# A change to a kernel

A Trainium2 kernel in Tile for eight cores. Each change is traced through the code before it is run; then its result is given, and at the end why.

## The inputs

From the reference program:

~~~python
kernel_name = 'mk_xattn_ffn_d1_seqx_r4_ec5ece'
~~~

The reference program's inputs, by name, type and shape, before any split over the cores:

~~~text
x: bfloat16 [8, 512, 256]
ctx_1024: bfloat16 [8, 1601, 256]
L0_xattn_Wq: bfloat16 [256, 256]
L0_xattn_bq: bfloat16 [256]
L0_xattn_Wk: bfloat16 [256, 256]
L0_xattn_bk: bfloat16 [256]
L0_xattn_Wv: bfloat16 [256, 256]
L0_xattn_bv: bfloat16 [256]
L0_xattn_Wo: bfloat16 [256, 256]
L0_xattn_bo: bfloat16 [256]
L0_ffn_w_gate: bfloat16 [704, 256]
L0_ffn_w_up: bfloat16 [704, 256]
L0_ffn_w_down: bfloat16 [256, 704]
~~~

## The kernel

This version passes the check below.

~~~python
from contextlib import ExitStack
import concourse.bass as bass
from concourse import mybir
from concourse.masks import make_identity
F32 = mybir.dt.float32
BF = mybir.dt.bfloat16
I32 = mybir.dt.int32
ALU = mybir.AluOpType
ACTF = mybir.ActivationFunctionType
AX = mybir.AxisListType
ALL = ("core_a", "core_b", "hbm")
B, S, D, SK, H, HD, FI = 8, 512, 256, 1601, 16, 16, 704
NT = 13
HORD = (0, 2, 4, 6, 1, 3, 5, 7)
GROUPS = [list(range(8))]
BIG = float(2**22)
SHRINK = 1.0 + 2.0**-20
def input_shard_spec():
    return {
        "x": (ALL, None, None),
        "ctx_1024": (ALL, None, None),
        "L0_ffn_w_gate": (ALL, None),
        "L0_ffn_w_up": (ALL, None),
        "L0_ffn_w_down": (ALL, None),
    }
def kernel(tc, ins, outs):
    nc = tc.nc
    with tc.sbuf_pool(name="const", bufs=1) as cp, tc.sbuf_pool(
        name="work", bufs=3
    ) as wp, tc.sbuf_pool(name="single", bufs=1) as lp, tc.sbuf_pool(name="pt", bufs=5) as ptp, tc.psum_pool(
        name="psM", bufs=1
    ) as psM, tc.tile_pool(
        name="dr", bufs=1, space=bass.MemoryType.DRAM
    ) as dp:
        _kernel(tc, nc, ins, outs, cp, lp, wp, ptp, psM, dp)
def _kernel(tc, nc, ins, outs, cp, lp, wp, ptp, psM, dp):
    x_d, ctx_d, out_d = ins["x"], ins["ctx_1024"], outs[0]
    ET = mybir.EngineType
    every = {ET.PE, ET.Activation, ET.DVE, ET.Pool}
    es = ExitStack()
    es.enter_context(tc.manual_schedule(engines=every))
    V, A, G, T = nc.vector, nc.scalar, nc.gpsimd, nc.tensor
    xs = cp.tile([128, 4, D], BF, name="xs")
    xsrc = x_d[0].rearrange("(t p) d -> p t d", p=128)
    wnat = {k: cp.tile([128, 2, D], BF, name="n" + k) for k in ("Wq", "Wk", "Wv", "Wo")}
    cx = cp.tile([128, 12, D], BF, name="cx")
    cxl = cp.tile([65, D], BF, name="cxl")
    csrc = ctx_d[0, 0:1536].rearrange("(p t) d -> p t d", t=12)
    bcol = cp.tile([128, 4, 2], BF, name="bcol")
    bo_b = cp.tile([128, D], BF, name="bo_b")
    wsh = cp.tile([128, 3, 11, 16], BF, name="wsh")
    def wload(eng, k):
        eng.dma_start(out=wnat[k][:], in_=ins["L0_xattn_" + k][:, :].rearrange("(b p) d -> p b d", p=128))
    def bload(i, k):
        nc.sync.dma_start(
            out=bcol[:, i], in_=ins["L0_xattn_" + k][:].rearrange("(b p) -> p b", p=128), allow_slow_non_contiguous=True
        )
    nc.sync.dma_start(out=xs[:, 0:2], in_=xsrc[:, 0:2])
    wload(A, "Wk")
    nc.sync.dma_start(out=cx[:, 0:4], in_=csrc[:, 0:4])
    wload(nc.sync, "Wq")
    bload(0, "bq")
    bload(1, "bk")
    wload(nc.sync, "Wv")
    nc.sync.dma_start(out=cx[:, 4:8], in_=csrc[:, 4:8])
    nc.sync.dma_start(out=cx[:, 8:12], in_=csrc[:, 8:12])
    nc.sync.dma_start(out=cxl[:], in_=ctx_d[0, 1536:1601])
    nc.sync.dma_start(out=xs[:, 2:4], in_=xsrc[:, 2:4])
    for i, k in enumerate(("w_gate", "w_up", "w_down")):
        nc.sync.dma_start(
            out=wsh[:, i], in_=ins["L0_ffn_" + k][:, :].flatten().rearrange("(p n c) -> p n c", p=128, c=16)
        )
    wload(nc.sync, "Wo")
    bload(2, "bv")
    nc.sync.dma_start(out=bo_b[:], in_=ins["L0_xattn_bo"][:].unsqueeze(0).to_broadcast([128, D]))
    warm = cp.tile([128, 1], F32, name="warm")
    mhalf = cp.tile([128, 4], F32, name="mhalf")
    G.memset(mhalf[:], -0.5)
    pows = cp.tile([128, 2], F32, name="pows")
    facs = cp.tile([128, 2], F32, name="facs")
    for tl, v0, v1 in ((pows, -0.5, 0.5), (facs, -1.0 / 6.0, -SHRINK)):
        G.memset(tl[:, 0:1], v0)
        G.memset(tl[:, 1:2], v1)
    A.activation(out=warm[:], in_=mhalf[:, 0:1], func=ACTF.Exp)
    ident = cp.tile([128, 128], BF, name="ident")
    make_identity(nc, ident[:])
    pi = cp.tile([128, 1], I32, name="pi")
    G.iota(pi[:], pattern=[[0, 1]], base=0, channel_multiplier=1)
    vaug = cp.tile([128, NT, H, HD + 1], BF, name="vaug")
    V.tensor_scalar(out=pi[:], in0=pi[:], scalar1=16, scalar2=4, op0=ALU.bitwise_and, op1=ALU.logical_shift_right)
    msk = cp.tile([128, 2], F32, name="msk")
    V.tensor_copy(out=msk[:, 1:2], in_=pi[:])
    V.tensor_scalar(out=msk[:, 0:1], in0=msk[:, 1:2], scalar1=-1.0, scalar2=1.0, op0=ALU.mult, op1=ALU.add)
    bcf = cp.tile([128, 2, 2], F32, name="bcf")
    bqm = cp.tile([128, 2, 2], F32, name="bqm")
    def rstd(mv, n):
        ve = wp.tile([128, 2], F32, name="ve", tag="ve")
        r = wp.tile([128, 2], F32, name="rs", tag="rs")
        G.tensor_scalar(out=ve[:, :n], in0=mv[:, :n, 1], scalar1=1e-5, scalar2=1.0, op0=ALU.add, op1=ALU.mult)
        G.tensor_tensor(out=r[:, :n], in0=ve[:, :n], in1=mhalf[:, :n], op=ALU.pow)
        return r
    xn = cp.tile([128, 4, D], BF, name="xn")
    def ln1(t0):
        st = wp.tile([128, 2, 6], F32, name="st", tag="st")
        mv = wp.tile([128, 2, 2], F32, name="mv", tag="mv")
        for t in range(2):
            V.bn_stats(out=st[:, t], in_=xs[:, t0 + t])
        for t in range(2):
            V.bn_aggr(out=mv[:, t], in_=st[:, t])
        r1 = rstd(mv, 2)
        yield
        for t in range(2):
            V.tensor_scalar(
                out=xn[:, t0 + t], in0=xs[:, t0 + t], scalar1=mv[:, t, 0:1], scalar2=r1[:, t : t + 1], op0=ALU.subtract, op1=ALU.mult
            )
    def act_copy(out, in_):
        A.activation(out=out, in_=in_, func=ACTF.Copy)
    def dve_copy(out, in_):
        V.tensor_copy(out=out, in_=in_)
    wT = {k: cp.tile([128, 2, D], BF, name="T" + k) for k in wnat}
    xnT = cp.tile([128, 2, S], BF, name="xnT")
    qz = cp.tile([128, 2, 2, S], BF, name="qz")
    cT = cp.tile([128, 2, SK], BF, name="cT")
    kT = cp.tile([128, 2, SK], BF, name="kT")
    def m_tile(shape, dt, name):
        return psM.tile(shape, dt, name=name, tag="m")
    def wtrans(k, pt, copy):
        ps = pt([128, 2, 256], BF, "wtp")
        for ki in range(2):
            for ob in range(2):
                T.transpose(out=ps[:, ki, ob * 128 : ob * 128 + 128], in_=wnat[k][:, ob, ki * 128 : ki * 128 + 128], identity=ident[:])
        copy(wT[k][:], ps[:])
    def xtrans(t0, pt, copy):
        ps = pt([128, 2, 256], BF, "xtp")
        for ki in range(2):
            for t in range(2):
                T.transpose(out=ps[:, ki, t * 128 : t * 128 + 128], in_=xn[:, t0 + t, ki * 128 : ki * 128 + 128], identity=ident[:])
        copy(xnT[:, :, t0 * 128 : t0 * 128 + 256], ps[:])
    def qproj(b, q0, pt, split):
        ps = pt([128, 256], F32, "qps")
        for ki in range(2):
            T.matmul(ps[:], lhsT=wT["Wq"][:, ki, b * 128 : b * 128 + 128], rhs=xnT[:, ki, q0 : q0 + 256], start=ki == 0, stop=ki == 1)
        V.tensor_scalar(out=qz[:, b, 0, q0 : q0 + 256], in0=ps[:], scalar1=bcf[:, 0, b : b + 1], scalar2=msk[:, 0:1], op0=ALU.add, op1=ALU.mult)
        if split:
            A.activation(out=qz[:, b, 1, q0 : q0 + 256], in_=ps[:], func=ACTF.Identity, scale=msk[:, 1:2], bias=bqm[:, b, 1:2])
        else:
            V.tensor_scalar(out=qz[:, b, 1, q0 : q0 + 256], in0=ps[:], scalar1=bcf[:, 0, b : b + 1], scalar2=msk[:, 1:2], op0=ALU.add, op1=ALU.mult)
    def ctrans(c, pt, copies):
        n = 512 if c < 3 else 65
        o = c * 512
        ps = pt([128, 2, 512], BF, "ctp")
        for ki in range(2):
            for j in range(4 if c < 3 else 1):
                src = cx[:, 4 * c + j] if c < 3 else cxl[:]
                m = 128 if c < 3 else 65
                T.transpose(out=ps[:, ki, j * 128 : j * 128 + m], in_=src[:, ki * 128 : ki * 128 + 128], identity=ident[:m, :m])
        if len(copies) == 1:
            copies[0](cT[:, :, o : o + n], ps[:, :, :n])
        else:
            for ki in range(2):
                copies[ki](cT[:, ki, o : o + n], ps[:, ki, :n])
    def kproj(c, b, pt, act):
        n = 512 if c < 3 else 65
        o = c * 512
        ps = pt([128, 512], F32, "kps")
        for ki in range(2):
            T.matmul(ps[:, :n], lhsT=wT["Wk"][:, ki, b * 128 : b * 128 + 128], rhs=cT[:, ki, o : o + n], start=ki == 0, stop=ki == 1)
        if act:
            A.activation(out=kT[:, b, o : o + n], in_=ps[:, :n], func=ACTF.Identity, bias=bcf[:, 1, b : b + 1])
        else:
            V.tensor_scalar(out=kT[:, b, o : o + n], in0=ps[:, :n], scalar1=bcf[:, 1, b : b + 1], scalar2=None, op0=ALU.add)
    def vproj(t0, pt, copy):
        nj, m = (2, 128) if t0 < 12 else (1, 65)
        ps = pt([128, 2, H, HD], F32, "vps")
        for j in range(nj):
            kk = (t0 + j) * 128
            for ki in range(2):
                T.matmul(ps[:m, j], lhsT=cT[:, ki, kk : kk + m], rhs=wT["Wv"][:, ki], start=ki == 0, stop=ki == 1)
        copy(vaug[:m, t0 : t0 + nj, :, :HD], ps[:m, :nj])
    with tc.psum_pool(name="psP", bufs=6) as psP:
        def p_tile(shape, dt, name):
            return psP.tile(shape, dt, name=name, tag="p")
        ln = ln1(0)
        next(ln)
        G.memset(vaug[:, :, :, HD : HD + 1], 1.0)
        wtrans("Wk", p_tile, act_copy)
        ctrans(0, p_tile, (act_copy, dve_copy))
        wtrans("Wq", p_tile, act_copy)
        for _ in ln:
            pass
        V.tensor_copy(out=bcf[:], in_=bcol[:, 0:2])
        V.tensor_tensor(out=bqm[:], in0=bcf[:, 0].unsqueeze(2).to_broadcast([128, 2, 2]), in1=msk[:].unsqueeze(1).to_broadcast([128, 2, 2]), op=ALU.mult)
        kproj(0, 0, p_tile, True)
        xtrans(0, p_tile, dve_copy)
        qproj(0, 0, p_tile, True)
        wtrans("Wv", p_tile, dve_copy)
    def quant_steps(src, dst, nb, floor, tag, wp=wp):
        P = 128
        am = wp.tile([P, nb], F32, name="am", tag="am" + tag)
        sc = wp.tile([P, nb], F32, name="sc", tag="sc" + tag)
        rs = wp.tile([P, nb], F32, name="rq", tag="rq" + tag)
        t = wp.tile([P, nb, 16], F32, name="qt", tag="qt" + tag)
        M = wp.tile([P, nb, 16], F32, name="qM", tag="qM" + tag)
        V.tensor_reduce(out=am[:], in_=src, axis=AX.X, op=ALU.max, apply_absolute_value=True)
        V.tensor_scalar(out=sc[:], in0=am[:], scalar1=1.0 / 6.0, scalar2=floor, op0=ALU.mult, op1=ALU.max)
        V.tensor_scalar(out=rs[:], in0=sc[:], scalar1=SHRINK, scalar2=None, op0=ALU.mult)
        yield
        V.reciprocal(out=rs[:], in_=rs[:])
        V.tensor_tensor(out=t[:], in0=src, in1=rs[:].unsqueeze(2).to_broadcast([P, nb, 16]), op=ALU.mult)
        yield
        V.tensor_scalar(out=M[:].bitcast(I32), in0=t[:].bitcast(I32), scalar1=0x7FFFFFFF, scalar2=None, op0=ALU.bitwise_and)
        V.tensor_scalar(out=M[:], in0=M[:], scalar1=1.0, scalar2=BIG, op0=ALU.max, op1=ALU.mult)
        G.tensor_tensor(out=t[:], in0=t[:], in1=M[:], op=ALU.add)
        G.tensor_tensor(out=t[:], in0=t[:], in1=M[:], op=ALU.subtract)
        G.tensor_tensor(out=dst, in0=t[:], in1=sc[:].unsqueeze(2).to_broadcast([P, nb, 16]), op=ALU.mult)
    def quant(*args):
        for _ in quant_steps(*args):
            pass
    gT = cp.tile([128, 2, 2, FI], BF, name="gT")
    dT = cp.tile([128, 6, D], BF, name="dT")
    gn = [cp.tile([128, 6, D], BF, name="gn%d" % k) for k in range(2)]
    dn = cp.tile([128, 2, FI], BF, name="dn")
    wq_s = cp.tile([128, 528], BF, name="wq_s")
    def weights_gather():
        wall = cp.tile([128, 8, 528], BF, name="wall")
        with tc.collective(replica_groups=GROUPS, shared_outs=[wall[:]], sems=1) as cc:
            inc = cc.remote_dma_broadcast_einops(wall[:], wq_s[:], remote_sem=cc.sems[0], repeat="R p f -> S p R f")
            cc.wait_inc(cc.sems[0], inc, acquire=[wall[:]])
        wd = dp.tile([3, 8, 128, 176], BF, name="wd")
        for k in range(3):
            nc.sync.dma_start(out=wd[k].rearrange("r p f -> p r f"), in_=wall[:, :, k * 176 : k * 176 + 176])
        wfl = wd[:].rearrange("k r p f -> k (r p f)")
        for k in range(2):
            gsrc = wfl[k].rearrange("(o d) -> o d", d=D)
            nc.sync.dma_start(out=gn[k][:, 0:5], in_=gsrc[0:640].rearrange("(t p) d -> p t d", p=128))
            nc.sync.dma_start(out=gn[k][0:64, 5], in_=gsrc[640:704])
        nc.sync.dma_start(out=dn[:], in_=wfl[2].rearrange("(b p i) -> p b i", b=2, p=128))
    def gtrans(k, ki, hh):
        ps = m_tile([128, 384], BF, "gtp")
        n = 384 if hh == 0 else 320
        for t in range(3):
            m = min(128, n - t * 128)
            T.transpose(out=ps[:, t * 128 : t * 128 + m], in_=gn[k][:m, 3 * hh + t, ki * 128 : ki * 128 + 128], identity=ident[:m, :m])
        V.tensor_copy(out=gT[:, ki, k, 384 * hh : 384 * hh + n], in_=ps[:, :n])
    def dtrans(hh):
        ps = m_tile([128, 2, D], BF, "dtp")
        for j in range(2):
            t = 2 * hh + j
            m = 128 if t < 5 else 64
            for b in range(2):
                T.transpose(out=ps[:m, j, b * 128 : b * 128 + 128], in_=dn[:, b, t * 128 : t * 128 + m], identity=ident[:])
        if hh < 2:
            V.tensor_copy(out=dT[:, 2 * hh : 2 * hh + 2], in_=ps[:])
        else:
            V.tensor_copy(out=dT[:, 4], in_=ps[:, 0])
            V.tensor_copy(out=dT[:64, 5], in_=ps[:64, 1])
    crow = cp.tile([128, D], F32, name="crow_sb")
    xr = cp.tile([128, 4, D], F32, name="xr")
    def const_row():
        ps = m_tile([128, D], F32, "crow")
        for ki in range(2):
            T.matmul(ps[:], lhsT=bcol[:, 2, ki : ki + 1].to_broadcast([128, 128]), rhs=wT["Wo"][:, ki], start=ki == 0, stop=ki == 1)
        V.tensor_tensor(out=crow[:], in0=ps[:], in1=bo_b[:], op=ALU.add)
        for t in range(4):
            G.tensor_tensor(out=xr[:, t], in0=xs[:, t], in1=crow[:], op=ALU.add)
    def rest():
        mt, dc = m_tile, dve_copy
        vproj(0, mt, dc)
        yield
        vproj(2, mt, dc)
        yield
        wqs = quant_steps(wsh[:].rearrange("p k n c -> p (k n) c"), wq_s[:].rearrange("p (n c) -> p n c", c=16), 33, 1e-12, "w", lp)
        for c in (1, 2, 3):
            ctrans(c, mt, (dc,))
            yield
            kproj(c, 0, mt, False)
            if c == 1:
                next(wqs)
            yield
            vproj(4 * c, mt, dc)
            if c == 1:
                next(wqs)
            yield
            if c < 3:
                vproj(4 * c + 2, mt, dc)
                if c == 1:
                    for _ in wqs:
                        pass
                    weights_gather()
                yield
        qproj(1, 0, mt, False)
        yield
        ln = ln1(2)
        next(ln)
        for c in range(4):
            kproj(c, 1, mt, False)
            if c == 2:
                for _ in ln:
                    pass
            yield
        xtrans(2, mt, dc)
        yield
        qproj(0, 256, mt, False)
        yield
        qproj(1, 256, mt, False)
        yield
        wtrans("Wo", mt, dc)
        yield
        const_row()
        yield
        for k in range(2):
            for ki in range(2):
                gtrans(k, ki, 0)
                yield
                gtrans(k, ki, 1)
                yield
        for hh in range(3):
            dtrans(hh)
            yield
    def gather(qt, y):
        ev = cp.tile([128, 8, D], BF, name="every%d" % qt)
        with tc.collective(replica_groups=GROUPS, shared_outs=[ev[:]], sems=1) as cc:
            inc = cc.remote_dma_broadcast_einops(ev[:], y[:], remote_sem=cc.sems[0], repeat="R p f -> S p R f")
            cc.wait_inc(cc.sems[0], inc, acquire=[ev[:]])
        nc.sync.dma_start(out=out_d[:, qt * 128 : qt * 128 + 128, :].rearrange("r p d -> p r d"), in_=ev[:])
    def ffn(qt, O):
        def transp(src, nblk, name):
            ps = m_tile([128, nblk, 128], BF, name + "p")
            o = wp.tile([128, nblk, 128], BF, name=name, tag=name)
            for i in range(nblk):
                w = min(128, src.shape[1] - i * 128)
                T.transpose(out=ps[:w, i], in_=src[:, i * 128 : i * 128 + w], identity=ident[:])
                if w < 128:
                    V.tensor_copy(out=o[:, :i], in_=ps[:, :i])
                    V.tensor_copy(out=o[:w, i], in_=ps[:w, i])
                    return o
            V.tensor_copy(out=o[:], in_=ps[:])
            return o
        oT = transp(O, 2, "oT")
        yield
        ps = m_tile([128, D], F32, "aps")
        for ki in range(2):
            T.matmul(ps[:], lhsT=oT[:, ki], rhs=wT["Wo"][:, ki], start=ki == 0, stop=ki == 1)
        x2 = wp.tile([128, D], F32, name="x2", tag="x2")
        V.tensor_tensor(out=x2[:], in0=ps[:], in1=xr[:, qt], op=ALU.add)
        st = wp.tile([128, 6], F32, name="st2", tag="st2")
        mv = wp.tile([128, 1, 2], F32, name="mv2", tag="mv2")
        V.bn_stats(out=st[:], in_=x2[:])
        V.bn_aggr(out=mv[:, 0], in_=st[:])
        r = rstd(mv, 1)
        yield
        xm = wp.tile([128, 16, 16], F32, name="xm", tag="xm")
        V.tensor_scalar(out=xm[:].rearrange("p a b -> p (a b)"), in0=x2[:], scalar1=mv[:, 0, 0:1], scalar2=r[:, 0:1], op0=ALU.subtract, op1=ALU.mult)
        xq = wp.tile([128, D], BF, name="xq", tag="xq")
        quant(xm[:], xq[:].rearrange("p (a b) -> p a b", b=16), 16, 1e-12, "x")
        for _ in range(4):
            yield
        xT = transp(xq, 2, "xT")
        yield
        hq = wp.tile([128, FI], BF, name="hq", tag="hq")
        cw = FI // 4
        for hh in range(2):
            g_s = wp.tile([128, 2 * cw], F32, name="g_s", tag="g_s")
            a_s = wp.tile([128, 2 * cw], F32, name="a_s", tag="a_s")
            for j in range(2):
                c = 2 * hh + j
                ps = m_tile([128, 2, 256], F32, "gu")
                for k in range(2):
                    for ki in range(2):
                        T.matmul(ps[:, k, :cw], lhsT=xT[:, ki], rhs=gT[:, ki, k, c * cw : c * cw + cw], start=ki == 0 and k == 0, stop=ki == 1, skip_group_check=True)
                V.tensor_copy(out=g_s[:, j * cw : j * cw + cw], in_=ps[:, 0, :cw])
                V.tensor_tensor(out=a_s[:, j * cw : j * cw + cw], in0=g_s[:, j * cw : j * cw + cw], in1=ps[:, 1, :cw], op=ALU.mult)
                yield
            h2 = wp.tile([128, 22, 16], F32, name="h2", tag="h2")
            A.activation(out=g_s[:], in_=g_s[:], func=ACTF.Tanh, scale=0.5)
            V.scalar_tensor_tensor(out=h2[:].rearrange("p a b -> p (a b)"), in0=g_s[:], scalar=1.0, in1=a_s[:], op0=ALU.add, op1=ALU.mult)
            quant(h2[:], hq[:, hh * 2 * cw : hh * 2 * cw + 2 * cw].rearrange("p (a b) -> p a b", b=16), 22, 2e-12, "h")
        for _ in range(5):
            yield
        hT = transp(hq, 6, "hT")
        yield
        ps = m_tile([128, D], F32, "dps")
        for t in range(6):
            m = 128 if t < 5 else 64
            T.matmul(ps[:], lhsT=hT[:m, t], rhs=dT[:m, t], start=t == 0, stop=t == 5)
        y = wp.tile([128, D], BF, name="y", tag="y")
        V.scalar_tensor_tensor(out=y[:], in0=ps[:], scalar=0.5, in1=x2[:], op0=ALU.mult, op1=ALU.add)
        gather(qt, y)
    def make_groups():
        out = []
        for ci, (q0, n) in enumerate(((0, 256), (256, 128), (384, 128))):
            per = 512 // n
            for b in range(2):
                banks = []
                for c in range(3):
                    for hs in (HORD[:4], HORD[4:]):
                        for t0 in range(4 * c, 4 * c + 4, per):
                            for h in hs:
                                banks.append([(h, t0 + j, j * n) for j in range(per)])
                gs = [(banks[i : i + 3], 128, 512) for i in range(0, len(banks), 3)]
                tl = [[(2 * k, 12, 0), (2 * k + 1, 12, n)] for k in range(4)]
                gs += [(tl[0:2], 65, 2 * n), (tl[2:4], 65, 2 * n)]
                for i, g in enumerate(gs):
                    out.append((ci, q0, n, b, i == 0, i == len(gs) - 1) + g)
        return out
    pools = ExitStack()
    psS = pools.enter_context(tc.psum_pool(name="psS", bufs=2))
    groups = make_groups()
    pts = {}
    Os = {}
    acc = None
    def emit_qk(i):
        ci, q0, n, b, first, last, banks, rows, w = groups[i]
        sp = psS.tile([128, 3, 512], F32, name="S", tag="S")
        pt = ptp.tile([128, 3, 512], BF, name="P", tag="P")
        for bi, bank in enumerate(banks):
            for h, t, col in bank:
                r = 32 * (h // 2)
                T.matmul(
                    sp[:rows, bi, col : col + n],
                    lhsT=kT[r : r + 32, b, t * 128 : t * 128 + rows],
                    rhs=qz[r : r + 32, b, h % 2, q0 : q0 + n],
                    start=True,
                    stop=True,
                    tile_position=(r, 0),
                    skip_group_check=True,
                )
        nb = len(banks)
        A.activation(out=pt[:rows, :nb, :w], in_=sp[:rows, :nb, :w], func=ACTF.Exp, scale=0.25)
        pts[i] = pt
    def emit_av(i):
        nonlocal acc
        ci, q0, n, b, first, last, banks, rows, w = groups[i]
        nq = n // 128
        pt = pts.pop(i)
        if first:
            acc = psM.tile([128, nq, 8, HD + 1], F32, name="acc", tag="acc")
        st = first
        for bi, bank in enumerate(banks):
            for h, t, col in bank:
                for q in range(nq):
                    T.matmul(
                        acc[:, q, h],
                        lhsT=pt[:rows, bi, col + q * 128 : col + q * 128 + 128],
                        rhs=vaug[:rows, t, b * 8 + h],
                        start=st,
                        stop=t == 12,
                        skip_group_check=True,
                    )
                    st = False
        if last:
            if b == 0:
                Os[ci] = wp.tile([128, nq, D], BF, name="O", tag="O%d" % ci)
            rec = wp.tile([128, nq, 8], F32, name="rec", tag="rec%d" % nq)
            V.reciprocal(out=rec[:], in_=acc[:, :, :, HD])
            V.tensor_tensor(
                out=Os[ci][:, :, b * 128 : b * 128 + 128].rearrange("p q (h d) -> p q h d", d=HD),
                in0=acc[:, :, :, :HD],
                in1=rec[:].unsqueeze(3).to_broadcast([128, nq, 8, HD]),
                op=ALU.mult,
            )
            return b == 1
        return False
    def ffn_tail(qt, O):
        bk = psS.tile([128, 3, 512], F32, name="bk", tag="S")
        gu = psS.tile([128, 3, 2, 256], F32, name="gub", tag="S")
        A.activation(out=warm[:], in_=O[:, 128:129], func=ACTF.Silu)
        def transp(src, dst, ps, w):
            for i in range(2):
                wi = min(128, w - 128 * i)
                T.matmul(ps[:wi, i * 128 : i * 128 + 128], lhsT=src[:, i * 128 : i * 128 + wi], rhs=ident[:], start=True, stop=True, skip_group_check=True)
        oT = lp.tile([128, 2, 128], BF, name="oTl", tag="oTl")
        transp(O, oT, bk[:, 0], 256)
        V.tensor_copy(out=oT[:, 0], in_=bk[:, 0, 0:128])
        act_copy(oT[:, 1], bk[:, 0, 128:256])
        for ki in range(2):
            T.matmul(bk[:, 1, 0:256], lhsT=oT[:, ki], rhs=wT["Wo"][:, ki], start=ki == 0, stop=ki == 1)
        x2 = lp.tile([128, D], F32, name="x2l", tag="x2l")
        V.tensor_tensor(out=x2[:], in0=bk[:, 1, 0:256], in1=xr[:, qt], op=ALU.add)
        st = lp.tile([128, 6], F32, name="stl", tag="stl")
        mv = lp.tile([128, 2], F32, name="mvl", tag="mvl")
        V.bn_stats(out=st[:], in_=x2[:])
        V.bn_aggr(out=mv[:], in_=st[:])
        xc = lp.tile([128, 16, 16], F32, name="xc", tag="xc")
        V.tensor_scalar(out=xc[:].rearrange("p a b -> p (a b)"), in0=x2[:], scalar1=mv[:, 0:1], scalar2=None, op0=ALU.subtract)
        ve = lp.tile([128, 1], F32, name="vel", tag="vel")
        r = lp.tile([128, 2], F32, name="rl", tag="rl")
        G.tensor_scalar(out=ve[:], in0=mv[:, 1:2], scalar1=1e-5, scalar2=1.0, op0=ALU.add, op1=ALU.mult)
        G.tensor_tensor(out=r[:], in0=ve[:].to_broadcast([128, 2]), in1=pows[:], op=ALU.pow)
        G.tensor_tensor(out=r[:], in0=r[:], in1=facs[:], op=ALU.mult)
        def quant2(src, dst, nb, tag, late, r):
            am = lp.tile([128, nb], F32, name="am", tag="am" + tag)
            sc = lp.tile([128, nb], F32, name="sc", tag="sc" + tag)
            rs = lp.tile([128, nb], F32, name="rq", tag="rq" + tag)
            t = lp.tile([128, nb, 16], F32, name="qt", tag="qt" + tag)
            M = lp.tile([128, nb, 16], F32, name="qM", tag="qM" + tag)
            full = [128, nb, 16]
            V.tensor_reduce(out=am[:], in_=src, axis=AX.X, op=ALU.max, apply_absolute_value=True)
            V.tensor_scalar(out=sc[:], in0=am[:], scalar1=-1.0 / 6.0 if r is None else r[:, 0:1], scalar2=-1e-12, op0=ALU.mult, op1=ALU.min)
            V.tensor_scalar(out=rs[:], in0=sc[:], scalar1=-SHRINK if r is None else r[:, 1:2], scalar2=None, op0=ALU.mult)
            V.reciprocal(out=rs[:], in_=rs[:])
            (V if late else G).tensor_tensor(out=t[:], in0=src, in1=rs[:].unsqueeze(2).to_broadcast(full), op=ALU.mult)
            A.activation(out=M[:], in_=t[:], func=ACTF.Abs, scale=BIG)
            yield
            V.scalar_tensor_tensor(out=t[:], in0=M[:], scalar=BIG, in1=t[:], op0=ALU.max, op1=ALU.add)
            V.scalar_tensor_tensor(out=t[:], in0=M[:], scalar=BIG, in1=t[:], op0=ALU.max, op1=ALU.subtract)
            (V if late else G).tensor_tensor(out=dst, in0=t[:], in1=sc[:].unsqueeze(2).to_broadcast(full), op=ALU.mult)
        xq = lp.tile([128, D], BF, name="xql", tag="xql")
        for _ in quant2(xc[:], xq[:].rearrange("p (a b) -> p a b", b=16), 16, "xl", True, r):
            pass
        xT = lp.tile([128, 2, 128], BF, name="xTl", tag="xTl")
        transp(xq, xT, bk[:, 2], 256)
        V.tensor_copy(out=xT[:, 0], in_=bk[:, 2, 0:128])
        act_copy(xT[:, 1], bk[:, 2, 128:256])
        hq = lp.tile([128, FI], BF, name="hql", tag="hql")
        s = lp.tile([128, FI], F32, name="sl", tag="sl")
        h = lp.tile([128, 44, 16], F32, name="hl", tag="hl")
        cws = (256, 256, 192)
        def project(c):
            o, cw = c * 256, cws[c]
            for k in range(2):
                for ki in range(2):
                    T.matmul(gu[:, c, k, :cw], lhsT=xT[:, ki], rhs=gT[:, ki, k, o : o + cw], start=ki == 0 and k == 0, stop=ki == 1, skip_group_check=True)
            A.activation(out=s[:, o : o + cw], in_=gu[:, c, 0, :cw], func=ACTF.Silu)
        def hidden(c):
            o, cw = c * 256, cws[c]
            hf = h[:].rearrange("p a b -> p (a b)")
            V.tensor_tensor(out=hf[:, o : o + cw], in0=s[:, o : o + cw], in1=gu[:, c, 1, :cw], op=ALU.mult)
            g = quant2(h[:, o // 16 : (o + cw) // 16], hq[:, o : o + cw].rearrange("p (a b) -> p a b", b=16), cw // 16, "hl%d" % c, c == 2, None)
            next(g)
            return g
        hT = lp.tile([128, 6, 128], BF, name="hTl", tag="hTl")
        def down(c):
            ps = bk[:, (2, 0, 2)[c]]
            transp(hq[:, c * 256 : c * 256 + cws[c]], hT, ps, cws[c])
            if c < 2:
                act_copy(hT[:, 2 * c : 2 * c + 2], ps[:, 0:256].rearrange("p (a b) -> p a b", b=128))
            else:
                act_copy(hT[:, 4], ps[:, 0:128])
                V.tensor_copy(out=hT[:64, 5], in_=ps[:64, 128:256])
            for t in (2 * c, 2 * c + 1):
                m = 128 if t < 5 else 64
                T.matmul(bk[:, 1, 0:256], lhsT=hT[:m, t], rhs=dT[:m, t], start=t == 0, stop=t == 5)
        for c in range(3):
            project(c)
        g0 = hidden(0)
        g1 = hidden(1)
        for _ in g0:
            pass
        g2 = hidden(2)
        for _ in g1:
            pass
        down(0)
        for _ in g2:
            pass
        down(1)
        down(2)
        y = lp.tile([128, D], BF, name="yl", tag="yl")
        V.tensor_tensor(out=y[:], in0=bk[:, 1, 0:256], in1=x2[:], op=ALU.add)
        gather(qt, y)
    front, back = [], [rest()]
    def run_side(gens):
        while gens:
            try:
                next(gens[0])
                return
            except StopIteration:
                gens.pop(0)
    emit_qk(0)
    emit_qk(1)
    run_side(back)
    run_side(back)
    queue = [0, 1]
    for i in range(2, len(groups) + 2):
        if i == 37:
            es.close()
            es.enter_context(tc.manual_schedule(engines={ET.PE, ET.Activation}))
        run_side(front)
        if i < len(groups):
            emit_qk(i)
            queue.append(i)
        k = 1 if len(queue) <= 3 else 2
        if queue and groups[queue[0]][4] and queue[0] > 0 and len(queue) == 3 and i < len(groups):
            k = 0
        for _ in range(k):
            if queue:
                j = queue.pop(0)
                if emit_av(j):
                    ci = groups[j][0]
                    if ci == 0:
                        front.append(ffn(0, Os[0][:, 0]))
                        back.append(ffn(1, Os[0][:, 1]))
                    elif ci == 1:
                        front.append(ffn(2, Os[1][:, 0]))
        run_side(back)
    while queue:
        emit_av(queue.pop(0))
    while front or back:
        run_side(front)
        run_side(back)
    es.close()
    with tc.manual_schedule(engines=every):
        ffn_tail(3, Os[2][:, 0])
    pools.close()
~~~

## The check

Each version is built for the chip and then run in the instruction-level simulator with its race detector on. The run must end, and the outputs must be finite and agree with the reference within bounds. A version can fail by a data race, a semaphore race, a deadlock, NaN or inf, wrong values, a read of memory that it has not written, or a refusal by the build. The simulator fills memory that was never written with NaN and refuses most reads of bytes that still belong to an earlier tile. Tile gives a tile its slot at its first write; tiles of one tag take their slots in the order in which the code first writes them, while other ready work may be reordered; a deadlock over slots is found when the kernel is built.

## Change 1, to the kernel above

~~~diff
--- before.py
+++ after.py
@@ -28,12 +28,12 @@
     with tc.sbuf_pool(name="const", bufs=1) as cp, tc.sbuf_pool(
         name="work", bufs=3
     ) as wp, tc.sbuf_pool(name="single", bufs=1) as lp, tc.sbuf_pool(name="pt", bufs=5) as ptp, tc.psum_pool(
-        name="psM", bufs=1
-    ) as psM, tc.tile_pool(
+        name="psA", bufs=1
+    ) as psA, tc.tile_pool(
         name="dr", bufs=1, space=bass.MemoryType.DRAM
     ) as dp:
-        _kernel(tc, nc, ins, outs, cp, lp, wp, ptp, psM, dp)
-def _kernel(tc, nc, ins, outs, cp, lp, wp, ptp, psM, dp):
+        _kernel(tc, nc, ins, outs, cp, lp, wp, ptp, psA, dp)
+def _kernel(tc, nc, ins, outs, cp, lp, wp, ptp, psA, dp):
     x_d, ctx_d, out_d = ins["x"], ins["ctx_1024"], outs[0]
     ET = mybir.EngineType
     every = {ET.PE, ET.Activation, ET.DVE, ET.Pool}
@@ -122,8 +122,10 @@
     qz = cp.tile([128, 2, 2, S], BF, name="qz")
     cT = cp.tile([128, 2, SK], BF, name="cT")
     kT = cp.tile([128, 2, SK], BF, name="kT")
+    mstack = ExitStack()
+    mpool = None
     def m_tile(shape, dt, name):
-        return psM.tile(shape, dt, name=name, tag="m")
+        return mpool.tile(shape, dt, name=name, tag="m")
     def wtrans(k, pt, copy):
         ps = pt([128, 2, 256], BF, "wtp")
         for ki in range(2):
@@ -328,12 +330,7 @@
             ps = m_tile([128, nblk, 128], BF, name + "p")
             o = wp.tile([128, nblk, 128], BF, name=name, tag=name)
             for i in range(nblk):
-                w = min(128, src.shape[1] - i * 128)
-                T.transpose(out=ps[:w, i], in_=src[:, i * 128 : i * 128 + w], identity=ident[:])
-                if w < 128:
-                    V.tensor_copy(out=o[:, :i], in_=ps[:, :i])
-                    V.tensor_copy(out=o[:w, i], in_=ps[:w, i])
-                    return o
+                T.transpose(out=ps[:, i], in_=src[:, i * 128 : i * 128 + 128], identity=ident[:])
             V.tensor_copy(out=o[:], in_=ps[:])
             return o
         oT = transp(O, 2, "oT")
@@ -358,26 +355,36 @@
         xT = transp(xq, 2, "xT")
         yield
         hq = wp.tile([128, FI], BF, name="hq", tag="hq")
-        cw = FI // 4
-        for hh in range(2):
-            g_s = wp.tile([128, 2 * cw], F32, name="g_s", tag="g_s")
-            a_s = wp.tile([128, 2 * cw], F32, name="a_s", tag="a_s")
-            for j in range(2):
-                c = 2 * hh + j
-                ps = m_tile([128, 2, 256], F32, "gu")
+        for o, cw in ((0, 384), (384, 320)):
+            gu = wp.tile([128, 2, 384], F32, name="gu", tag="gus")
+            for c in range(0, cw, 128):
+                w = min(128, cw - c)
+                ps = m_tile([128, 2, 128], F32, "gup")
                 for k in range(2):
                     for ki in range(2):
-                        T.matmul(ps[:, k, :cw], lhsT=xT[:, ki], rhs=gT[:, ki, k, c * cw : c * cw + cw], start=ki == 0 and k == 0, stop=ki == 1, skip_group_check=True)
-                V.tensor_copy(out=g_s[:, j * cw : j * cw + cw], in_=ps[:, 0, :cw])
-                V.tensor_tensor(out=a_s[:, j * cw : j * cw + cw], in0=g_s[:, j * cw : j * cw + cw], in1=ps[:, 1, :cw], op=ALU.mult)
+                        T.matmul(ps[:, k, :w], lhsT=xT[:, ki], rhs=gT[:, ki, k, o + c : o + c + w], start=ki == 0 and k == 0, stop=ki == 1, skip_group_check=True)
+                V.tensor_copy(out=gu[:, :, c : c + w], in_=ps[:, :, :w])
                 yield
-            h2 = wp.tile([128, 22, 16], F32, name="h2", tag="h2")
-            A.activation(out=g_s[:], in_=g_s[:], func=ACTF.Tanh, scale=0.5)
-            V.scalar_tensor_tensor(out=h2[:].rearrange("p a b -> p (a b)"), in0=g_s[:], scalar=1.0, in1=a_s[:], op0=ALU.add, op1=ALU.mult)
-            quant(h2[:], hq[:, hh * 2 * cw : hh * 2 * cw + 2 * cw].rearrange("p (a b) -> p a b", b=16), 22, 2e-12, "h")
+            h2 = wp.tile([128, 24, 16], F32, name="h2", tag="h2")
+            hf = h2[:].rearrange("p a b -> p (a b)")
+            V.tensor_tensor(out=gu[:, 1, :cw], in0=gu[:, 0, :cw], in1=gu[:, 1, :cw], op=ALU.mult)
+            A.activation(out=gu[:, 0, :cw], in_=gu[:, 0, :cw], func=ACTF.Tanh, scale=0.5)
+            V.scalar_tensor_tensor(out=hf[:, :cw], in0=gu[:, 0, :cw], scalar=1.0, in1=gu[:, 1, :cw], op0=ALU.add, op1=ALU.mult)
+            quant(h2[:, : cw // 16], hq[:, o : o + cw].rearrange("p (a b) -> p a b", b=16), cw // 16, 2e-12, "h%d" % o)
         for _ in range(5):
             yield
-        hT = transp(hq, 6, "hT")
+        hT = wp.tile([128, 6, 128], BF, name="hT", tag="hT")
+        for hh in range(2):
+            ps = m_tile([128, 3, 128], BF, "hTp")
+            for j in range(3):
+                t = 3 * hh + j
+                w = 128 if t < 5 else 64
+                T.transpose(out=ps[:w, j], in_=hq[:, t * 128 : t * 128 + w], identity=ident[:])
+            if hh == 0:
+                V.tensor_copy(out=hT[:, 0:3], in_=ps[:])
+            else:
+                V.tensor_copy(out=hT[:, 3:5], in_=ps[:, 0:2])
+                V.tensor_copy(out=hT[:64, 5], in_=ps[:64, 2])
         yield
         ps = m_tile([128, D], F32, "dps")
         for t in range(6):
@@ -405,6 +412,7 @@
         return out
     pools = ExitStack()
     psS = pools.enter_context(tc.psum_pool(name="psS", bufs=2))
+    mpool = mstack.enter_context(tc.psum_pool(name="psM", bufs=1))
     groups = make_groups()
     pts = {}
     Os = {}
@@ -434,7 +442,7 @@
         nq = n // 128
         pt = pts.pop(i)
         if first:
-            acc = psM.tile([128, nq, 8, HD + 1], F32, name="acc", tag="acc")
+            acc = psA.tile([128, nq, 8, HD + 1], F32, name="acc", tag="acc")
         st = first
         for bi, bank in enumerate(banks):
             for h, t, col in bank:
@@ -566,6 +574,10 @@
                 return
             except StopIteration:
                 gens.pop(0)
+    def delayed(n, gen):
+        for _ in range(n):
+            yield
+        yield from gen
     emit_qk(0)
     emit_qk(1)
     run_side(back)
@@ -575,6 +587,8 @@
         if i == 37:
             es.close()
             es.enter_context(tc.manual_schedule(engines={ET.PE, ET.Activation}))
+            mstack.close()
+            mpool = mstack.enter_context(tc.psum_pool(name="psN", bufs=2))
         run_side(front)
         if i < len(groups):
             emit_qk(i)
@@ -589,7 +603,7 @@
                     ci = groups[j][0]
                     if ci == 0:
                         front.append(ffn(0, Os[0][:, 0]))
-                        back.append(ffn(1, Os[0][:, 1]))
+                        back.append(delayed(7, ffn(1, Os[0][:, 1])))
                     elif ci == 1:
                         front.append(ffn(2, Os[1][:, 0]))
         run_side(back)
@@ -601,4 +615,5 @@
     es.close()
     with tc.manual_schedule(engines=every):
         ffn_tail(3, Os[2][:, 0])
+    mstack.close()
     pools.close()
~~~

### Trace

1. The hunks in order.
 - Pool `psM` of `kernel` is renamed `psA`; it is still PSUM with `bufs=1`.
 - `mstack` and `mpool` appear. `m_tile` takes tag "m" from whichever pool `mpool` names.
 - `transp` in `ffn` loses its partial-width branch.
 - The gate/up part of `ffn` works in chunks of 384 and 320 columns, with PSUM tiles `gup` [128,2,128] F32 and SBUF tags "gus", "h0" and "h384". The hidden transpose is split into two `hTp` tiles [128,3,128] BF.
 - `mpool` opens as `psM` with `bufs=1` after `psS`.
 - `acc` moves to `psA`.
 - `delayed` is added.
 - At `i == 37`, `psM` closes and `psN` opens with `bufs=2`.
 - `ffn(1)` is delayed by 7 steps.
 - `mstack.close()` comes before `pools.close()`.

2. Names. Is `mpool` bound when `m_tile` first runs? The preamble passes `p_tile`, not `m_tile`. The first `m_tile` call is in `rest()`, started by `run_side(back)` after `emit_qk(1)`, and `mpool = mstack.enter_context(...)` stands above that. The rebinding at 37 is in the body of `_kernel` itself, so the closure sees it. Both names resolve.

3. Which work falls on either side of i = 37? `rest()` yields 2 for the first vprojs, 4+4+3 in the c loop, 1 for qproj, 4 for kproj, 1 for xtrans, 2 for qproj, 1 for wtrans, 1 for const_row, 8 for gtrans and 3 for dtrans, which is 34. Before i=37 there are 2+35 = 37 calls of `run_side(back)`, so `rest()` is exhausted by then.
 For ci=0 each b has 48 banks in 16 groups plus 2 tail groups, so groups 0..35. At i=20 the queue is [18,19,20] and k=0; at i=21 two are popped. At i=37 the queue is [35,36,37] and 35 is popped, so `ffn(0)` and `ffn(1)` are appended after the switch. No generator holds a `psM` tile across the close, and `psN` serves the `ffn` tiles only.

4. PSUM banks before 37. `psA`: `acc` is 2*8*17*4 = 1088 bytes, one bank. `psP` with 6 banks is closed before `psS` opens. `psS`: [128,3,512] F32 is 6144 bytes or three banks, times 2 is six. `psM`: the largest tile is `ctp`, 2*512*2 = 2048 bytes, one bank. 1+6+1 = 8. The Trainium skill's PSUM page gives eight 2 KiB banks per partition, so the space is exactly full.

5. PSUM banks after 37. `psM` gives back its one bank. `psN` asks `bufs=2` of tag "m". Its tiles are `oTp` and `xTp` at 2*128*2 = 512 bytes, `aps` and `dps` at 1024, `gup` at 2*128*4 = 1024 and `hTp` at 3*128*2 = 768. The largest is 1024 bytes, so the question is whether two slots of 1 KiB may lie in the one remaining bank. The halving of `gu` and the split of the hidden transpose make sense only under that assumption.
 Tile pads a PSUM slot to one bank, and two live tiles never share a bank. The two slots therefore need two banks: 1+6+2 = 9 against 8.

6. Could another pool have let go of a bank by then? `psS` is entered in `pools` and closed at the very end; `emit_qk` still writes it after 37 and `ffn_tail` takes two slots of it. `psA` is held by the `with` in `kernel`, and `acc` for ci=1 and ci=2 is written after 37. Neither is free, and only the single bank of `psM` returns. On these rules the allocation has no place for the second slot.

7. The other reading, for completeness: if slots were packed at 1024 bytes, both would lie in one bank. The PE would write, say, the second `gup` while `V.tensor_copy(out=gu[:, :, c : c + w], in_=ps[:, :, :w])` reads the first. The PSUM page says that a TensorE write and a VectorE read in one bank and quadrant collide even at disjoint columns. Tile's bank tracking is stated within a tensor; whether two slots count as one is not shown. Accumulation would survive, because each group's matmuls are emitted contiguously under PE manual order, so no other `start` comes in the middle of a group.

8. The new `ffn` arithmetic. For o=0, cw=384, c is 0, 128, 256 with w=128. For o=384, cw=320, w is 128, 128, 64, and `gT` columns end at 384+320 = 704. `start` is true only at k=0, ki=0; the k=1 columns have their bits cleared by that first matmul and are overwritten, then added to. Each of `gu[:, 0]` and `gu[:, 1]` is written up to cw before use. `h2` is read up to 24 and then 20 blocks, as `hf[:, :cw]` wrote. The value is (tanh(g/2)+1)*g*u, twice silu(g)*u, which the floor 2e-12 and `scalar=0.5` in the last step match.

9. Operands of the new lines. `V.tensor_copy` from `ps[:, :, :w]` has one PSUM input. The product reads `gu` twice from SBUF at partition 0. `transp` is now called only with 256 columns. For the second `hTp`, j=2 is t=5 with w=64; the copies read `ps[:, 0:2]` and `ps[:64, 2]`, both written, and `dT[:64, 5]` pairs with `hT[:64, 5]`. The bf16 runs are even and aligned.

10. SBUF. Const tiles come to about 95.7 kB, "pt" 15360 bytes, work about 67 kB with the new tags tripled, and single about 26 kB. That is near 204 kB of about 212,800 bytes, more than 5 KiB of margin.

11. Slots and order. `delayed(7, ...)` only adds empty trips. `ffn(0)`, `ffn(1)` and `ffn(2)` share work tags with three buffers, and each "m" tile is copied out in the same step in which it is written, so no cycle of slots shows. `mstack` closes before `pools`, in stack order.

12. Weighing. The arithmetic, coverage and SBUF space hold. The one fault is `psN` with `bufs=2`: nine banks are wanted while `psA` and `psS` hold seven of eight. It would be met while the kernel is built, ahead of any simulated access. A builder that packed half banks would leave either a pass or the collision of step 7. The forecast is a refusal for lack of PSUM space.

Verdict before the run: the build refuses it (chance of passing: 27 in 100).

### Result

The version was refused by the build.

~~~text
ValueError: Not enough space for pool "psN" with 4 kb per partition, max_allocated=0 in MemoryType.PSUM. There was 1 banks left
Pool allocated at kernel.py:661
~~~

## Why change 1 failed

Another version passed the same check. Against the failing version (the hunks that bear on the fault; 3 others are left out):

~~~diff
--- before.py
+++ after.py
@@ -123,7 +123,12 @@
     cT = cp.tile([128, 2, SK], BF, name="cT")
     kT = cp.tile([128, 2, SK], BF, name="kT")
     mstack = ExitStack()
-    mpool = None
+    mpool = mbank = None
+    mturn = 0
+    def m_half():
+        nonlocal mturn
+        mturn ^= 1
+        return mbank[:, mturn]
     def m_tile(shape, dt, name):
         return mpool.tile(shape, dt, name=name, tag="m")
     def wtrans(k, pt, copy):
@@ -588,7 +593,7 @@
             es.close()
             es.enter_context(tc.manual_schedule(engines={ET.PE, ET.Activation}))
             mstack.close()
-            mpool = mstack.enter_context(tc.psum_pool(name="psN", bufs=2))
+            mbank = mstack.enter_context(tc.psum_pool(name="psN", bufs=1)).tile([128, 2, 256], F32, name="mbank")
         run_side(front)
         if i < len(groups):
             emit_qk(i)
~~~

At `i == 37`, `mstack.close()` frees the one bank of `psM`. The next line opens `tc.psum_pool(name="psN", bufs=2)` with seven banks still held. `psA` has one, because `acc` needs 2*8*17*4 = 1088 bytes. `psS` has six: a [128, 3, 512] F32 tile is 6144 bytes, or three banks, and there are two slots.

The largest tile that `psN` serves is 1024 bytes (`aps`, `gup`, `dps`), but each PSUM slot is padded to a whole bank. Two slots therefore ask for 2*2048 = 4096 bytes, which is the message's "4 kb per partition" against "1 banks left". Nine banks are wanted of eight.

The deciding rule is that padding, a rule of Tile. The message confirms it, and the PSUM page of the Trainium skill gives the eight banks of 2 KiB.

The repair cures this. `psN` is opened with `bufs=1` and holds one tile, `mbank`, of [128, 2, 256] F32: 2*256*4 = 2048 bytes, exactly the free bank. `m_half` flips `mturn` and returns `mbank[:, mturn]`, so the two halves are views of one tile rather than two slots.

On a chip. The build refuses this version, so no program exists and nothing reaches a chip.

The trace in hindsight. The forecast was right. Step 5 decided it, with the bank counts of steps 4 and 6: two padded slots against the one bank that `psM` returns. The message settles the open question of step 5, whether two 1 KiB slots may lie in one bank: they may not. The remark there that the smaller tiles "make sense only under that assumption" is a guess at intent. Step 7's collision between packed slots, raised as a doubt, never arises in this version. The passing version does put two halves into one bank, but as one tile, where Tile orders two engines' accesses to the same bank within a tensor.

To carry over. When a change opens a PSUM pool or raises its `bufs`, count whole banks per slot, however small the tiles, and add the banks of every pool still open at that point. To split one free bank in two, the halves have to be slices of a single tile.
